# A change to a kernel

A Trainium2 kernel in raw Bass. Each change is traced through the code before it is run; then its result is given, and at the end why.

## The inputs

From the reference program:

~~~python
kernel_name = 'mk_early_fusion_d2_tok_img512_r4_6f2d3e'
~~~

The reference program's inputs, by name, type and shape:

~~~text
x: float32 [32, 1, 128, 128]
txt: float32 [32, 77, 128]
L0_tok_W1_w: float32 [128, 256]
L0_tok_W1_b: float32 [128]
L0_tok_W1_sw: float32 [128, 256]
L0_tok_W1_sb: float32 [128]
L0_tok_W2_w: float32 [128, 256]
L0_tok_W2_b: float32 [128]
L0_tok_W2_sw: float32 [128, 256]
L0_tok_W2_sb: float32 [128]
L0_tok_W3_w: float32 [128, 128]
L0_tok_W3_b: float32 [128]
L0_tok_eps_in1: float32 [256]
L0_tok_eps_out1: float32 [128]
L0_tok_eps_in2: float32 [256]
L0_tok_eps_out2: float32 [128]
L0_attn_w_qkv: float32 [384, 128]
L0_attn_w_proj: float32 [128, 128]
L0_attn_b_proj: float32 [128]
L0_ffn_gfc1_w: float32 [128, 128]
L0_ffn_gfc1_b: float32 [128]
L0_ffn_gfc2_w: float32 [8, 128]
L0_ffn_gfc2_b: float32 [8]
L0_ffn_W1: float32 [512, 128]
L0_ffn_b1: float32 [512]
L0_ffn_W2: float32 [128, 512]
L0_ffn_b2: float32 [128]
L0_ffn_ln_g: float32 [128]
L0_ffn_ln_b: float32 [128]
L0_ffn_tv_W1: float32 [8, 512, 128]
L0_ffn_tv_b1: float32 [8, 512]
L0_ffn_tv_W2: float32 [8, 128, 512]
L0_ffn_tv_b2: float32 [8, 128]
L0_ffn_tv_ln_g: float32 [8, 128]
L0_ffn_tv_ln_b: float32 [8, 128]
L1_attn_Wq: float32 [128, 128]
L1_attn_bq: float32 [128]
L1_attn_Wk: float32 [128, 128]
L1_attn_bk: float32 [128]
L1_attn_Wv: float32 [128, 128]
L1_attn_bv: float32 [128]
L1_attn_Wp: float32 [128, 128]
L1_attn_bp: float32 [128]
L1_ffn_gate_w: float32 [8, 128]
L1_ffn_biases: float32 [8]
L1_ffn_w1: float32 [8, 128, 256]
L1_ffn_w3: float32 [8, 128, 256]
L1_ffn_w2: float32 [8, 256, 128]
L1_ffn_sw1: float32 [128, 256]
L1_ffn_sw3: float32 [128, 256]
L1_ffn_sw2: float32 [256, 128]
~~~

## The kernel

This version passes the check below. Parts that the changes do not touch are left out, as marked.

~~~python
from contextlib import ExitStack
import concourse.bass as bass
from concourse import mybir
P = 128
B, NP_, NT, D = 32, 64, 77, 128
N = NP_ + NT
T = B * N
NTAIL = N - P
CH = 376
NCH = T // CH
SUB = 94
NSUB = CH // SUB
H, HD = 8, 16
KC = 40
HT = H * NTAIL
E = 8
F = 512
HID = 256
FW = F + 5
# ... lines 20 to 25 left out
AX = mybir.AxisListType.X
# ... lines 27 to 46 left out
def is_known(u):
    return isinstance(u, int)
def reuse(eng, sem, u, depth):
    if is_known(u):
        if u >= depth:
            eng.wait_ge(sem, u - depth + 1)
    else:
        eng.wait_ge(sem, u - depth + 1)
def reuse3(eng, sem, u):
    if not is_known(u) or u >= 2:
        eng.wait_ge(sem, u * 3 - 3)
def run_steps(eng, units, lag, body, head):
    total = units + lag
    rounds = (units - head) // 2
    for t in range(head):
        body(t, t % 2)
    with eng.Fori(0, rounds) as i:
        for r in range(2):
            body(i * 2 + (head + r), r)
    for t in range(head + 2 * rounds, total):
        body(t, t % 2)
def live(t, k, units):
    return not is_known(t) or 0 <= t - k < units
def early_fusion(nc, x, txt, tok, attn0, ffn, attn1, moe, const, out, stop=99):
    with ExitStack() as ctx:
        def sb(name, shape, dt=F32, scope=None):
            return (scope or ctx).enter_context(nc.sbuf_tensor(name, shape, dt))
        sems = {}
        def S(name):
            if name not in sems:
                sems[name] = ctx.enter_context(nc.semaphore(name))
            return sems[name]
        ps = [ctx.enter_context(nc.psum_tensor(f"ps{i}", [P, 512], F32)) for i in range(2)]
        ps3a = ctx.enter_context(nc.psum_tensor("ps3a", [P, 3, 512], F32))
        ps3b = ctx.enter_context(nc.psum_tensor("ps3b", [P, 3, 512], F32))
        bank = [ps[0][:, :], ps[1][:, :]] + [ps3a[:, i, :] for i in range(3)] + [ps3b[:, i, :] for i in range(3)]
        hT = sb("hT", [P, T])
        xn = sb("xn", [P, T])
# ... lines 85 to 87 left out
        pq = sb("pq", [P, 2, P])
        small = sb("small", [P, 64])
        early = ctx.enter_context(ExitStack())
        arena = sb("arena", [P, B * FW + B * F], scope=early)
        def C(name, rows=P):
            a, n = CONST[name]
            return cst[0:rows, a:a + n]
        def V(name, rows=P):
            return vec[0:rows, VEC[name]:VEC[name] + 1]
        def W(name):
            return wT[:, SLOT[name], :]
# ... lines 99 to 104 left out
        ident = C("ident")
# ... lines 106 to 117 left out
        tvln = sb("tvln", [P, 2, E], scope=early)
        used[0] = 0
        a_u = take(2 * N).rearrange("p (k n) -> p k n", k=2)
        a_x = take(2 * N).rearrange("p (k n) -> p k n", k=2)
        a_v = take(2 * 2 * P).rearrange("p (k m n) -> p k m n", k=2, m=2)
        a_e = take(2 * 2 * N).rearrange("p (k m n) -> p k m n", k=2, m=2)
        a_t = take(2 * 2 * N).rearrange("p (k m n) -> p k m n", k=2, m=2)
        a_m = take(2 * 6).rearrange("p (k m) -> p k m", k=2)
# ... lines 126 to 138 stand in the diff
        wparts = sb("wparts", [P, 2, 3 * (E + 1) * HID], F32R)
        ln_late = sb("ln_late", [P, 4, CH])
        middle = ctx.enter_context(ExitStack())
        wraw_e = sb("wraw_e", [P, 3 * (E + 1) * HID], scope=middle)
# ... lines 143 to 146 left out
        arena = sb("arena1", [P, 13000], scope=middle)
        used[0] = 0
        b_x = take(2 * N).rearrange("p (k n) -> p k n", k=2)
        b_xt = take(2 * HT).rearrange("p (k n) -> p k n", k=2)
        b_ek = take(2 * HT).rearrange("p (k n) -> p k n", k=2)
        b_q = take(2 * N).rearrange("p (k n) -> p k n", k=2)
        b_k = take(2 * N).rearrange("p (k n) -> p k n", k=2)
        b_km = take(2 * H * N).rearrange("p (k h n) -> p k h n", k=2, h=H)
        b_qm = take(2 * HT).rearrange("p (k h n) -> p k h n", k=2, h=H)
        b_v = take(2 * H * P).rearrange("p (k h n) -> p k h n", k=2, h=H)
        b_vt = take(2 * P).rearrange("p (k n) -> p k n", k=2)
        b_nm = take(2 * 9).rearrange("p (k h) -> p k h", k=2)
        b_s = take(2 * 9).rearrange("p (k h) -> p k h", k=2)
        b_r = take(2 * 9).rearrange("p (k h) -> p k h", k=2)
        b_e = take(2 * 9 * N).rearrange("p (k h n) -> p k h n", k=2, h=9)
        b_tt = take(2 * HT).rearrange("p (k n) -> p k n", k=2)
        b_et = take(2 * H * N).rearrange("p (k h n) -> p k h n", k=2, h=H)
        b_ett = take(2 * N).rearrange("p (k n) -> p k n", k=2)
        b_o = take(2 * N).rearrange("p (k n) -> p k n", k=2)
# ... lines 166 to 190 left out
        def chunk(buf, c, n=CH):
            return buf[:, bass.ds(c * n, n)]
        def sample(buf, b):
            return buf[:, bass.ds(b * N, N)]
        def meet(eng, phase):
            eng.drain().then_inc(S("phases_met"), 1)
            eng.wait_ge(S("phases_met"), 5 * (PHASES.index(phase) + 1))
        def merged_dst(w, c, s):
            if w == 0:
# ... lines 200 to 205 stand in the diff
                for half in range(2):
                    turns.append(("x", [(xq[:, t, 4 * half + i, k * P:(k + 1) * P], P) for i in range(4)],
# ... lines 208 to 219 left out
        def _(sp):
# ... lines 221 to 224 left out
            for k, n in enumerate(("1", "2")):
                sp.dma_start(wraw[:, k, :], tok[f"W{n}_w"]).then_inc(S("noise_in"), 16)
# ... lines 227 to 327 left out
        def ln_dve(dve, name):
            done = NCH * NORMS.index(name)
            ln_a = ln_early if name in ("ln1", "ln2") else ln_late
            def body(t, r):
                dve.wait_ge(S("ln_rs"), t + (done + 1))
                dve.tensor_tensor(chunk(xn, t), bank[r][:, 0:CH], ln_a[:, r, :], ALU.mult).then_inc(S("ln_out"), 1)
                if name == "lnf":
                    dve.wait_ge(S("ln_out"), t + (done + 1))
                    dve.tensor_scalar(chunk(xn, t), chunk(xn, t), V("lng"), V("lnb"), ALU.mult, ALU.add).then_inc(S("lnf_aff"), 1)
                    dve.wait_ge(S("lnf_aff"), t + 1)
                    dve.tensor_tensor(chunk(hT, t), chunk(hT, t), chunk(xn, t), ALU.add)
                if name == "lnm":
                    dve.wait_ge(S("ln_out"), t + (done + 1))
                    dve.tensor_copy(chunk(xh, t), chunk(xn, t)).then_inc(S("xh_ready"), 1)
            for t in range(NCH):
                body(t, t % 4)
        @block.gpsimd
# ... lines 345 to 352 stand in the diff
            if stop > 2:
                run_steps(pool, B, 0, stage0, 2)
            for ph in ("ln2", "ffn"):
                meet(pool, ph)
            if stop > 4:
                pool.wait_ge(S("mg_act"), 32)
# ... lines 359 to 365 stand in the diff
            step = (E + 1) * HID
            for k in range(3):
                pool.wait_ge(S("w_high"), k + 1)
                pool.tensor_tensor(wparts[:, 1, k * step:(k + 1) * step], wraw_e[:, k * step:(k + 1) * step],
                                   wparts[:, 0, k * step:(k + 1) * step].bitcast(F32), ALU.subtract)
            if stop > 6:
# ... lines 372 to 387 stand in the diff
                pool.tensor_tensor(chunk(xl, c), chunk(xn, c), chunk(xh, c).bitcast(F32), ALU.subtract)
            meet(pool, "gate")
# ... lines 390 to 402 left out
        def _(pe):
            pe.wait_ge(S("const_in"), 16)
            pe.wait_ge(S("psum_zero"), 8)
            for u, (kind, srcs, _, rows) in enumerate(turns):
# ... lines 407 to 416 left out
                for i, (src, rows) in enumerate(srcs):
                    mm = pe.transpose(bank[u % 4][:, i * rows:(i + 1) * rows], src, ident[0:rows, 0:rows])
# ... lines 419 to 424 left out
            pe.matmul(bank[4][:, 2 * P:2 * P + 1], W("Wp"), V("bv"), start=True, stop=True).then_inc(S("wprod"), 1)
            for c in range(4):
# ... lines 427 to 429 left out
                for k in range(2):
                    pe.matmul(bank[0], W("n1a" if k == 0 else "n1b"), xT[:, k, cols], start=k == 0, stop=k == 1)
                for k in range(2):
                    mm = pe.matmul(bank[1], W("n2a" if k == 0 else "n2b"), xT[:, k, cols], start=k == 0, stop=k == 1)
                mm.then_inc(S("tok_g"), 1)
# ... lines 435 to 437 left out
                pe.matmul(bank[2 + c % 2], W("W3"), tokx[:, c % 2, :], start=True, stop=True).then_inc(S("tok_y"), 1)
            meet(pe, "ln1")
            if stop > 1:
# ... lines 441 to 481 stand in the diff
            meet(pe, "ffn")
            if stop > 4:
                def gate_step(t, r):
                    reuse(pe, S("gh_done"), t, 2)
                    pe.matmul(bank[r][:, 0:GB], W("gfc1"), chunk(xn, t, GB), start=True, stop=True).then_inc(S("gh_mm"), 1)
                run_steps(pe, B // 2, 0, gate_step, 2)
                pe.wait_ge(S("gh_sum"), B // 2)
                pe.matmul(bank[2][0:E, 0:B], W("gfc2")[:, 0:E], ghm[:, :], start=True, stop=True).then_inc(S("g_mm"), 1)
                pe.wait_ge(S("g9_ready"), 2)
                pe.matmul(bank[3][0:72, 0:B], C("rep", E + 1), g9[:, 0:B], start=True, stop=True).then_inc(S("grep_mm"), 1)
                pe.wait_ge(S("tvb_in"), 64)
                for k in range(5):
                    mm = pe.matmul(bank[4][:, k * B:(k + 1) * B], tvb[:, k * P:(k + 1) * P], g9[:, 0:B], start=True, stop=True, skip_group_check=True)
                mm.then_inc(S("bm_mm"), 1)
                pe.wait_ge(S("gblk_ready"), 1)
                def merge(n, r):
                    pe.wait_ge(S(f"tv_in{r}"), n * 32 + 32)
                    for s in range(4):
                        if not (is_known(n) and n == 0):
                            pe.wait_ge(S("mg_act" if s % 2 == 0 else "mg_dve"), n * 4 + (2 * r + s // 2 - 3))
                        for k in range(2):
                            mm = pe.matmul(bank[4 * r + s][:, k * 256:(k + 1) * 256], tvc[:, r, (2 * s + k) * P:(2 * s + k + 1) * P],
# ... lines 504 to 513 left out
                def ffn_step(t, r):
                    if live(t, 0, B):
                        pe.wait_ge(S("f_w1"), t + 1)
                        reuse(pe, S("f_h_act"), t, 2)
                        reuse(pe, S("f_h_dve"), t, 2)
                        for k in range(4):
                            mm = pe.matmul(bank[2 * r + k // 2][:, (k % 2) * N:(k % 2) * N + N], wst[:, r, k * P:(k + 1) * P],
                                           sample(xn, t), start=True, stop=True, skip_group_check=True)
                        mm.then_inc(S("f_mm"), 1)
                    if live(t, 1, B):
                        q = (r - 1) % 2
                        pe.wait_ge(S("f_w2"), t)
                        pe.wait_ge(S("f_h_act"), t)
# ... lines 527 to 533 stand in the diff
            meet(pe, "lnf")
            if stop > 5:
                ln_pe(pe, "lnf")
            meet(pe, "lna")
            if stop > 6:
# ... lines 539 to 562 stand in the diff
                        if not (is_known(t) and t == 1):
                            pe.wait_ge(S("b_e_ready"), (t - 2) * 3 + (g + 1))
                        n = 3 if g < 2 else 2
                        mm = pe.matmul(ps3a[:, g, 0:n * N], b_q[:, q, 0:P], b_km[:, q, 3 * g:3 * g + n, :].rearrange("p h n -> p (h n)"), start=True, stop=True)
# ... lines 567 to 591 stand in the diff
            meet(pe, "gate")
            if stop > 8:
                def route_step(t, r):
                    if live(t, 1, NCH):
                        pe.wait_ge(S("r_sc"), t)
                        reuse(pe, S("r_s"), t - 1, 2)
                    if live(t, 0, NCH):
                        reuse(pe, S("r_sc"), t, 2)
                        pe.matmul(bank[r][0:E, 0:CH], W("gate")[:, 0:E], chunk(xn, t), start=True, stop=True).then_inc(S("r_mm"), 1)
                    if live(t, 1, NCH):
                        q = (r - 1) % 2
                        for s in range(NSUB):
                            mm = pe.transpose(bank[2 + q][0:SUB, s * E:(s + 1) * E], m_sc[0:E, q, s * SUB:(s + 1) * SUB], ident[0:E, 0:E])
                        mm.then_inc(S("r_tr"), 1)
                run_steps(pe, NCH, 1, route_step, 4)
                pe.wait_ge(S("comb"), 1)
                for c in range(NCH):
                    if c >= 4:
                        pe.wait_ge(S("ct"), c - 3)
                    for s in range(NSUB):
                        mm = pe.transpose(bank[4 + c % 4][0:KC, s * SUB:(s + 1) * SUB], m_c40[0:SUB, c * NSUB + s, :], ident[0:SUB, 0:SUB])
                    mm.then_inc(S("ct_tr"), 1)
            meet(pe, "moe")
            if stop > 8:
                pe.sem_inc(S("m_tr"), 1)
                pe.sem_inc(S("m_y"), 3)
                def turn_out(cb):
                    pe.wait_ge(S("cb_taken"), cb + 1)
                    for s in range(NSUB):
                        mm = pe.transpose(bank[7][0:SUB, s * P:(s + 1) * P], m_f[:, s * SUB:(s + 1) * SUB], ident)
# ... lines 622 to 661 left out
        def _(act):
# ... lines 663 to 675 left out
            for u, (kind, srcs, dst, rows) in enumerate(turns):
                if u % 2 == 0:
                    act.wait_ge(S("turned"), u + 1)
                    act.copy(dst, bank[u % 4][:, 0:len(srcs) * rows].rearrange("p (a b) -> p a b", a=len(srcs))).then_inc(S("turned_act"), 1)
            act.wait_ge(S("wprod"), 1)
            act.copy(pq[:, :, :], bank[4][:, 0:2 * P].rearrange("p (a b) -> p a b", a=2)).then_inc(S("pq_ready"), 1)
            act.activation(V("bpn"), bank[4][:, 2 * P:2 * P + 1], ACT.Identity, bias=V("bp")).then_inc(S("pq_ready"), 1)
# ... lines 683 to 687 left out
            if stop > 1:
                ln_act(act, "ln1")
            meet(act, "attn0")
            def attn0_step(t, r):
                if live(t, 0, B):
                    act.wait_ge(S("a_u_done"), t + 1)
                    reuse(act, S("a_s_done"), t, 2)
                    act.copy(a_u[:, r, :], bank[0][:, 0:N]).then_inc(S("a_u_ready"), 1)
                if live(t, 1, B):
                    q = (r - 1) % 2
                    act.wait_ge(S("a_m_ready"), t)
                    reuse(act, S("a_t_done"), t - 1, 2)
# ... lines 700 to 711 stand in the diff
            meet(act, "ffn")
            if stop > 4:
                def gate_step(t, r):
                    act.wait_ge(S("gh_mm"), t + 1)
                    reuse(act, S("gh_sum"), t, 2)
                    act.activation(hbuf[:, r, 0:2, :].rearrange("p a n -> p (a n)"), bank[r][:, 0:GB], ACT.Relu, bias=V("gfc1_b")).then_inc(S("gh_done"), 1)
                run_steps(act, B // 2, 0, gate_step, 2)
                for w in range(2):
                    with act.Fori(4 * w, 4 * w + 4) as n:
                        for r in range(2):
                            for s in (0, 2):
                                act.wait_ge(S("mg_mm"), n * 8 + (4 * r + s + 1))
                                act.copy(merged_dst(w, n * 2 + (r - 8 * w), s),
                                         bank[4 * r + s].rearrange("p (g j b) -> p g j b", g=2, j=8)).then_inc(S("mg_act"), 1)
                act.wait_ge(S("bm_copied"), 1)
                act.wait_ge(S("mg_act"), 32)
                act.wait_ge(S("mg_dve"), 32)
# ... lines 729 to 742 stand in the diff
                ln_act(act, "lnf")
            meet(act, "lna")
            if stop > 6:
# ... lines 746 to 761 stand in the diff
                    for h in range(9):
                        if h % 3 == 0:
                            act.wait_ge(S("b_nm_ready"), (t - 1) * 3 + (h // 3 + 1))
                        rows = P if h < 8 else HT
                        ins = act.activation(b_e[0:rows, q, h, :], ps3a[0:rows, h // 3, (h % 3) * N:(h % 3) * N + N], ACT.Exp,
                                             bias=b_nm[0:rows, q, h:h + 1], accum_out=b_s[0:rows, q, h:h + 1])
# ... lines 768 to 774 stand in the diff
            meet(act, "gate")
            if stop > 8:
                def route_step(t, r):
                    act.wait_ge(S("r_mm"), t + 1)
                    reuse(act, S("r_tr"), t, 2)
                    act.copy(m_sc[0:E, r, :], bank[r][0:E, 0:CH]).then_inc(S("r_sc"), 1)
                run_steps(act, NCH, 0, route_step, 2)
# ... lines 782 to 784 left out
                for c in range(NCH):
                    act.wait_ge(S("ct_tr"), c + 1)
                    act.copy(m_ct[0:KC, c * CH:(c + 1) * CH], bank[4 + c % 4][0:KC, 0:CH]).then_inc(S("ct"), 1)
            meet(act, "moe")
            if stop > 8:
                act.sem_inc(S("cb_taken"), 1)
                def out_act(n):
                    act.wait_ge(S("m_tr"), n + 1)
                    act.wait_ge(S("stored"), n * 16)
                    act.copy(m_o[0:SUB], bank[7][0:SUB].rearrange("p (s d) -> p s d", s=NSUB)).then_inc(S("out_copied"), 1)
# ... lines 795 to 821 left out
        def _(dve):
# ... lines 823 to 845 left out
            dve.tensor_scalar(W("Wp"), W("Wp"), D ** -0.5, None, ALU.mult).then_inc(S("wp_scaled"), 1)
# ... lines 847 to 854 left out
            for c in range(4):
# ... lines 856 to 874 left out
                dve.scalar_tensor_tensor(hT[:, 8 * c * N:(8 * c + 8) * N].rearrange("p (b n) -> p b n", n=N)[:, :, 0:NP_],
                                         bank[2 + c % 2].rearrange("p (b n) -> p b n", n=NP_), V("W3_b"),
                                         C("pos").unsqueeze(1).to_broadcast([P, 8, NP_]), ALU.add, ALU.add).then_inc(S("tok_h"), 1)
# ... lines 878 to 881 left out
            def attn0_step(t, r):
                if live(t, 2, B):
                    dve.wait_ge(S("a_e_ready"), t - 1)
                    dve.reciprocal(a_m[:, r, 4:5], a_m[:, r, 2:3]).then_inc(S("a_r"), 1)
                    dve.reciprocal(a_m[0:NTAIL, r, 5:6], a_m[0:NTAIL, r, 3:4]).then_inc(S("a_rt"), 1)
                    dve.wait_ge(S("a_r"), t - 1)
                    dve.tensor_scalar(a_e[:, r, 0, :], a_e[:, r, 0, :], a_m[:, r, 4:5], None, ALU.mult)
                    dve.wait_ge(S("a_rt"), t - 1)
                    dve.tensor_scalar(a_e[0:NTAIL, r, 1, :], a_e[0:NTAIL, r, 1, :], a_m[0:NTAIL, r, 5:6], None, ALU.mult).then_inc(S("a_a_ready"), 1)
                if live(t, 1, B):
                    q = (r - 1) % 2
                    dve.wait_ge(S("a_s_done"), t)
                    reuse(dve, S("a_e_ready"), t - 1, 2)
# ... lines 895 to 910 stand in the diff
            meet(dve, "ffn")
            if stop > 4:
                def gate_step(t, r):
                    dve.wait_ge(S("gh_done"), t + 1)
                    dve.tensor_reduce(ghm[:, bass.ds(t * 2, 2)], hbuf[:, r, 0:2, :], AX, ALU.add).then_inc(S("gh_sum"), 1)
                run_steps(dve, B // 2, 0, gate_step, 2)
# ... lines 917 to 919 left out
                dve.wait_ge(S("g9_ready"), 1)
                dve.tensor_scalar(g9[0:E, 0:B], bank[2][0:E, 0:B], 1.0 / N, g9[0:E, B:B + 1], ALU.mult, ALU.add).then_inc(S("g9_ready"), 1)
# ... lines 922 to 928 stand in the diff
                for w in range(2):
                    with dve.Fori(4 * w, 4 * w + 4) as n:
# ... lines 931 to 937 left out
                def ffn_step(t, r):
                    if live(t, 0, B):
# ... lines 940 to 951 stand in the diff
                ln_dve(dve, "lnf")
            meet(dve, "lna")
# ... lines 954 to 956 left out
                dve.tensor_copy(wparts[:, 0, k * step:(k + 1) * step], wraw_e[:, k * step:(k + 1) * step]).then_inc(S("w_high"), 1)
            if stop > 6:
# ... lines 959 to 1010 stand in the diff
            meet(dve, "gate")
            if stop > 8:
                dve.wait_ge(S("bias_in"), 16)
                def route_step(t, r):
                    dve.wait_ge(S("r_tr"), t + 1)
                    dve.tensor_copy(m_s[0:SUB, bass.ds(t * NSUB, NSUB), :], bank[2 + r][0:SUB, 0:NSUB * E].rearrange("p (s e) -> p s e", e=E)).then_inc(S("r_s"), 1)
                run_steps(dve, NCH, 0, route_step, 2)
                dve.wait_ge(S("r_s"), NCH)
                dve.tensor_copy(selr[0:KC, :], C("select", KC))
                count = [0]
                def chain(ins):
                    count[0] += 1
                    ins.then_inc(S("router"), 1)
# ... lines 1024 to 1093 left out
def diagonal(values, r):
    v = values[:, r].rearrange("p h n -> p (h n)")
    return bass.AP(v.tensor, v.offset, [v.ap[0], [P + HD, H], [1, HD]])
# ... lines 1097 to 1143 left out
~~~

## The check

Each version is built for the chip and then run in the instruction-level simulator with its race detector on. The run must end, and the outputs must be finite and agree with the reference within bounds. A version can fail by a data race, a semaphore race, a deadlock, NaN or inf, wrong values, a read of memory that it has not written, or a refusal by the build. The simulator fills memory that was never written with NaN and refuses most reads of bytes that still belong to an earlier tile.

## Change 1, to the kernel above

~~~diff
--- before.py
+++ after.py
@@ -126,13 +126,13 @@
         used[0] = 0
         w1m = take(B * FW).rearrange("p (b f) -> p b f", b=B)
         w2m = take(B * F).rearrange("p (b f) -> p b f", b=B)
-        tvc = sb("tvc", [72, 2, 1024], scope=early)
+        tvc = sb("tvc", [P, 2, 1024], scope=early)
         tvb = sb("tvb", [E + 1, F + D], scope=early)
         g9 = sb("g9", [E + 1, B + 1], scope=early)
-        gblk = sb("gblk", [72, 8, B], scope=early)
+        gblk = sb("gblk", [P, 8, B], scope=early)
         gcol = sb("gcol", [72, B], scope=early)
         ghm = sb("ghm", [P, B], scope=early)
-        wst = sb("wst", [P, 2, FW + F], scope=early)
+        wst = sb("wst", [P, 2, 2 * F], scope=early)
         hbuf = sb("hbuf", [P, 2, 4, N], scope=early)
         ln_early = wst[:, :, :].rearrange("p k n -> p (k n)")[:, 0:4 * CH].rearrange("p (k n) -> p k n", k=4)
         early.close()
@@ -200,6 +200,8 @@
                 return w1m[:, :, 0:F].rearrange("p b (j g) -> p g j b", j=8)[:, bass.ds(c * 8 + 2 * s, 2)]
             v = w2m[:, :, :].rearrange("p b (k j g) -> p g k j b", k=4, j=8)
             return v[:, bass.ds(c * 2 + s // 2, 1), 2 * (s % 2):2 * (s % 2) + 2].rearrange("p a k j b -> p (a k) j b")
+        def merged_bias(b, k):
+            return w1m[:, bass.ds(b, 1), F + k]
         turns = []
         for t in range(2):
             for k in range(2):
@@ -345,8 +347,10 @@
         def _(pool):
             pool.memset(V("eps"), LN_EPS).then_inc(S("eps_set"), 1)
             pool.memset(g9[:, B:B + 1], 1.0).then_inc(S("g9_ones"), 1)
-            for ph in ("ln1", "attn0"):
-                meet(pool, ph)
+            meet(pool, "ln1")
+            pool.memset(tvc[64:P, :, :], 0.0).then_inc(S("tvc_zero"), 1)
+            pool.memset(gblk[64:P, :, :], 0.0).then_inc(S("tvc_zero"), 1)
+            meet(pool, "attn0")
             def stage0(t, r):
                 reuse(pool, S("a_v_done"), t, 2)
                 pool.tensor_copy(a_x[:, r, :], sample(xn, t)).then_inc(S("a_x_ready"), 1)
@@ -359,7 +363,7 @@
                 pool.wait_ge(S("mg_dve"), 32)
                 def stage_w(t, r):
                     reuse(pool, S("f_y"), t, 2)
-                    pool.tensor_copy(wst[:, r, FW:FW + F], w2m[:, bass.ds(t, 1), :].rearrange("p a f -> p (a f)")).then_inc(S("f_w2"), 1)
+                    pool.tensor_copy(wst[:, r, F:2 * F], w2m[:, bass.ds(t, 1), :].rearrange("p a f -> p (a f)")).then_inc(S("f_w2"), 1)
                 run_steps(pool, B, 0, stage_w, 2)
             meet(pool, "lnf")
             meet(pool, "lna")
@@ -372,16 +376,19 @@
                 pool.memset(b_v[:, :, :, :], 0.0).then_inc(S("b_v_zero"), 1)
             meet(pool, "attn1")
             def masked_keys(t, r):
-                reuse(pool, S("b_v_done"), t, 2)
-                pool.tensor_copy(b_x[:, r, :], sample(xn, t))
-                pool.tensor_copy(b_xt[:, r, :].rearrange("p (h n) -> p h n", h=H),
-                                 xn[:, bass.ds(t * N + P, NTAIL)].unsqueeze(1).to_broadcast([P, H, NTAIL])).then_inc(S("b_x_ready"), 1)
-                pool.wait_ge(S("b_k_ready"), t + 1)
-                reuse3(pool, S("b_s_done"), t)
-                pool.tensor_tensor(b_km[:, r], b_k[:, r, :].unsqueeze(1).to_broadcast([P, H, N]),
-                                   C("hmask").unsqueeze(2).to_broadcast([P, H, N]), ALU.mult).then_inc(S("b_km_ready"), 1)
+                if live(t, 0, B):
+                    pool.wait_ge(S("b_k_ready"), t + 1)
+                    reuse3(pool, S("b_s_done"), t)
+                    pool.tensor_tensor(b_km[:, r], b_k[:, r, :].unsqueeze(1).to_broadcast([P, H, N]),
+                                       C("hmask").unsqueeze(2).to_broadcast([P, H, N]), ALU.mult).then_inc(S("b_km_ready"), 1)
+                if live(t, 1, B):
+                    q = (r - 1) % 2
+                    reuse(pool, S("b_v_done"), t - 1, 2)
+                    pool.tensor_copy(b_x[:, q, :], sample(xn, t - 1))
+                    pool.tensor_copy(b_xt[:, q, :].rearrange("p (h n) -> p h n", h=H),
+                                     xn[:, bass.ds((t - 1) * N + P, NTAIL)].unsqueeze(1).to_broadcast([P, H, NTAIL])).then_inc(S("b_x_ready"), 1)
             if stop > 6:
-                run_steps(pool, B, 0, masked_keys, 2)
+                run_steps(pool, B, 1, masked_keys, 4)
             meet(pool, "lnm")
             for c in range(NCH if stop > 7 else 0):
                 pool.wait_ge(S("xh_ready"), c + 1)
@@ -441,41 +448,39 @@
                 ln_pe(pe, "ln1")
             meet(pe, "attn0")
             def attn0_step(t, r):
+                q = (r - 1) % 2
                 if live(t, 0, B):
                     reuse(pe, S("a_u_ready"), t, 1)
                     pe.matmul(bank[0][:, 0:N], pq[:, 0, :], sample(xn, t), start=True, stop=True).then_inc(S("a_u_done"), 1)
-                if live(t, 2, B):
-                    q = r
-                    pe.wait_ge(S("a_a_ready"), t - 1)
-                    reuse(pe, S("a_t_ready"), t - 2, 2)
+                if live(t, 3, B):
+                    pe.wait_ge(S("a_a_ready"), t - 2)
+                    reuse(pe, S("a_t_ready"), t - 3, 2)
                     tp = bank[5 + q]
                     pe.transpose(tp[:, 0:P], a_e[:, q, 0, 0:P], ident)
                     pe.transpose(tp[:, P:N], a_e[0:NTAIL, q, 1, 0:P], ident[0:NTAIL, 0:NTAIL])
                     pe.transpose(tp[0:NTAIL, N:N + P], a_e[:, q, 0, P:N], ident)
                     pe.transpose(tp[0:NTAIL, N + P:2 * N], a_e[0:NTAIL, q, 1, P:N], ident[0:NTAIL, 0:NTAIL]).then_inc(S("a_t_done"), 1)
                 if live(t, 1, B):
-                    q = (r - 1) % 2
                     pe.wait_ge(S("a_u_ready"), t)
                     reuse(pe, S("a_e_ready"), t - 1, 2)
                     sc = bank[1 + q]
                     pe.matmul(sc[:, 0:N], a_u[:, q, 0:P], sample(xn, t - 1), start=True, stop=True)
                     pe.matmul(sc[0:NTAIL, N:2 * N], a_u[:, q, P:N], sample(xn, t - 1), start=True, stop=True, skip_group_check=True).then_inc(S("a_s_done"), 1)
-                if live(t, 2, B):
-                    pe.wait_ge(S("a_x_ready"), t - 1)
-                    reuse(pe, S("a_v_ready"), t - 2, 1)
-                    pe.matmul(bank[7][:, 0:P], a_x[:, r, 0:P], pq[:, 1, :], start=True, stop=True)
-                    pe.matmul(bank[7][0:NTAIL, P:2 * P], a_x[:, r, P:N], pq[:, 1, :], start=True, stop=True, skip_group_check=True).then_inc(S("a_v_done"), 1)
                 if live(t, 3, B):
-                    q = (r - 3) % 2
-                    pe.wait_ge(S("a_v_ready"), t - 2)
-                    pe.wait_ge(S("a_t_ready"), t - 2)
-                    reuse(pe, S("a_h"), t - 3, 2)
-                    o = bank[3 + q][:, 0:N]
-                    pe.matmul(o, W("v0"), sample(xn, t - 3), start=True, stop=False)
-                    pe.matmul(o, a_v[:, q, 0, :], a_t[:, q, 0, :], start=False, stop=False)
-                    pe.matmul(o, a_v[0:NTAIL, q, 1, :], a_t[0:NTAIL, q, 1, :], start=False, stop=True).then_inc(S("a_o_done"), 1)
+                    pe.wait_ge(S("a_x_ready"), t - 2)
+                    reuse(pe, S("a_v_ready"), t - 3, 1)
+                    pe.matmul(bank[7][:, 0:P], a_x[:, q, 0:P], pq[:, 1, :], start=True, stop=True)
+                    pe.matmul(bank[7][0:NTAIL, P:2 * P], a_x[:, q, P:N], pq[:, 1, :], start=True, stop=True, skip_group_check=True).then_inc(S("a_v_done"), 1)
+                if live(t, 4, B):
+                    pe.wait_ge(S("a_v_ready"), t - 3)
+                    pe.wait_ge(S("a_t_ready"), t - 3)
+                    reuse(pe, S("a_h"), t - 4, 2)
+                    o = bank[3 + r][:, 0:N]
+                    pe.matmul(o, W("v0"), sample(xn, t - 4), start=True, stop=False)
+                    pe.matmul(o, a_v[:, r, 0, :], a_t[:, r, 0, :], start=False, stop=False)
+                    pe.matmul(o, a_v[0:NTAIL, r, 1, :], a_t[0:NTAIL, r, 1, :], start=False, stop=True).then_inc(S("a_o_done"), 1)
             if stop > 2:
-                run_steps(pe, B, 3, attn0_step, 6)
+                run_steps(pe, B, 4, attn0_step, 6)
             meet(pe, "ln2")
             if stop > 3:
                 ln_pe(pe, "ln2")
@@ -527,7 +532,7 @@
                         pe.wait_ge(S("f_h_dve"), t)
                         reuse(pe, S("f_res"), t - 1, 2)
                         for k in range(4):
-                            mm = pe.matmul(bank[4 + q][:, 0:N], wst[:, q, FW + k * P:FW + (k + 1) * P], hbuf[:, q, k, :],
+                            mm = pe.matmul(bank[4 + q][:, 0:N], wst[:, q, F + k * P:F + (k + 1) * P], hbuf[:, q, k, :],
                                            start=k == 0, stop=k == 3)
                         mm.then_inc(S("f_y"), 1)
                 run_steps(pe, B, 1, ffn_step, 4)
@@ -539,24 +544,33 @@
                 ln_pe(pe, "lna")
             meet(pe, "attn1")
             def attn1_step(t, r):
+                q = (r - 1) % 2
                 if live(t, 0, B):
-                    reuse(pe, S("b_vm_ready"), t, 1)
+                    reuse(pe, S("b_vm_ready"), t - 2, 1)
                     xs = sample(xn, t)
                     pe.matmul(bank[0][:, 0:N], W("Wq"), xs, start=True, stop=True)
                     pe.matmul(bank[0][:, N:2 * N], W("Wk"), xs, start=True, stop=True, skip_group_check=True).then_inc(S("b_qk_done"), 1)
-                if live(t, 2, B):
-                    pe.wait_ge(S("b_en_ready"), t - 1)
-                    pe.wait_ge(S("b_tt_ready"), t - 1)
-                    reuse(pe, S("b_et_act"), t - 2, 1)
-                    reuse(pe, S("b_et_dve"), t - 2, 1)
-                    ee = b_e[:, r]
+                if live(t, 4, B):
+                    pe.wait_ge(S("b_o_ready"), t - 3)
+                    pe.matmul(bank[1][:, 256:256 + N], W("Wp"), b_o[:, r, :], start=True, stop=True).then_inc(S("b_y_done"), 1)
+                if live(t, 3, B):
+                    pe.wait_ge(S("b_en_ready"), t - 2)
+                    pe.wait_ge(S("b_tt_ready"), t - 2)
+                    reuse(pe, S("b_et_act"), t - 3, 1)
+                    reuse(pe, S("b_et_dve"), t - 3, 1)
+                    ee = b_e[:, q]
                     for h in range(H):
                         pe.transpose(bank[5 + h // 4][:, (h % 4) * P:(h % 4) * P + P], ee[:, h, 0:P], ident)
                     pe.transpose(bank[7][:, 0:HT], ee[0:HT, 8, 0:P], ident[0:HT, 0:HT])
-                    pe.transpose(bank[7][0:HT, HT:HT + P], b_ek[:, r, :], ident)
-                    pe.matmul(bank[7][0:HT, HT + P:HT + N], b_tt[0:HT, r, :], C("dsel", HT), start=True, stop=True, skip_group_check=True).then_inc(S("b_t_done"), 1)
+                    pe.transpose(bank[7][0:HT, HT:HT + P], b_ek[:, q, :], ident)
+                    pe.matmul(bank[7][0:HT, HT + P:HT + N], b_tt[0:HT, q, :], C("dsel", HT), start=True, stop=True, skip_group_check=True).then_inc(S("b_t_done"), 1)
+                if live(t, 2, B):
+                    pe.wait_ge(S("b_x_ready"), t - 1)
+                    pe.wait_ge(S("b_k_ready"), min(t + 1, B) if is_known(t) else t + 1)
+                    pe.matmul(bank[0][:, 0:P], b_x[:, r, 0:P], W("Wv"), start=True, stop=True)
+                    pe.matmul(bank[0][0:HT, P:2 * P], b_xt[:, r, :], W("Wv"),
+                              start=True, stop=True, skip_group_check=True).then_inc(S("b_v_done"), 1)
                 if live(t, 1, B):
-                    q = (r - 1) % 2
                     pe.wait_ge(S("b_km_ready"), t)
                     pe.wait_ge(S("b_qm_ready"), t)
                     for g in range(3):
@@ -567,25 +581,17 @@
                         if g == 2:
                             mm = pe.matmul(ps3a[0:HT, 2, 2 * N:3 * N], b_qm[:, q].rearrange("p h n -> p (h n)"), b_k[:, q, :], start=True, stop=True, skip_group_check=True)
                         mm.then_inc(S("b_s_done"), 1)
-                if live(t, 2, B):
-                    pe.wait_ge(S("b_et_act"), t - 1)
-                    pe.wait_ge(S("b_et_dve"), t - 1)
-                    reuse(pe, S("b_h"), t - 2, 1)
+                if live(t, 3, B):
+                    pe.wait_ge(S("b_et_act"), t - 2)
+                    pe.wait_ge(S("b_et_dve"), t - 2)
+                    pe.wait_ge(S("b_vm_ready"), t - 2)
+                    reuse(pe, S("b_h"), t - 3, 1)
                     o = bank[1][:, 0:N]
                     for h in range(H):
-                        pe.matmul(o, b_v[:, r, h, :], b_et[:, r, h, :], start=h == 0, stop=False)
-                    pe.matmul(o, b_vt[0:HT, r, :], b_ett[0:HT, r, :], start=False, stop=True).then_inc(S("b_o_done"), 1)
-                if live(t, 0, B):
-                    pe.wait_ge(S("b_x_ready"), t + 1)
-                    pe.wait_ge(S("b_k_ready"), t + 1)
-                    pe.matmul(bank[0][:, 0:P], b_x[:, r, 0:P], W("Wv"), start=True, stop=True)
-                    pe.matmul(bank[0][0:HT, P:2 * P], b_xt[:, r, :], W("Wv"),
-                              start=True, stop=True, skip_group_check=True).then_inc(S("b_v_done"), 1)
-                if live(t, 2, B):
-                    pe.wait_ge(S("b_o_ready"), t - 1)
-                    pe.matmul(bank[1][:, 256:256 + N], W("Wp"), b_o[:, r, :], start=True, stop=True).then_inc(S("b_y_done"), 1)
+                        pe.matmul(o, b_v[:, q, h, :], b_et[:, q, h, :], start=h == 0, stop=False)
+                    pe.matmul(o, b_vt[0:HT, q, :], b_ett[0:HT, q, :], start=False, stop=True).then_inc(S("b_o_done"), 1)
             if stop > 6:
-                run_steps(pe, B, 2, attn1_step, 4)
+                run_steps(pe, B, 4, attn1_step, 6)
             meet(pe, "lnm")
             if stop > 7:
                 ln_pe(pe, "lnm")
@@ -700,12 +706,12 @@
                     act.activation(a_e[:, q, 0, :], bank[1 + q][:, 0:N], ACT.Exp, bias=a_m[:, q, 0:1], scale=D ** -0.5, accum_out=a_m[:, q, 2:3])
                     act.activation(a_e[0:NTAIL, q, 1, :], bank[1 + q][0:NTAIL, N:2 * N], ACT.Exp, bias=a_m[0:NTAIL, q, 1:2], scale=D ** -0.5,
                                    accum_out=a_m[0:NTAIL, q, 3:4]).then_inc(S("a_e_ready"), 1)
-                if live(t, 2, B):
-                    act.wait_ge(S("a_v_done"), t - 1)
-                    reuse(act, S("a_o_done"), t - 2, 2)
-                    act.copy(a_v[:, r].rearrange("p m n -> p (m n)"), bank[7][:, 0:2 * P]).then_inc(S("a_v_ready"), 1)
+                if live(t, 3, B):
+                    act.wait_ge(S("a_v_done"), t - 2)
+                    reuse(act, S("a_o_done"), t - 3, 2)
+                    act.copy(a_v[:, (r - 3) % 2].rearrange("p m n -> p (m n)"), bank[7][:, 0:2 * P]).then_inc(S("a_v_ready"), 1)
             if stop > 2:
-                run_steps(act, B, 2, attn0_step, 4)
+                run_steps(act, B, 3, attn0_step, 4)
             meet(act, "ln2")
             if stop > 3:
                 ln_act(act, "ln2")
@@ -729,14 +735,13 @@
                 def ffn_step(t, r):
                     if live(t, 0, B):
                         reuse(act, S("f_mm"), t, 2)
-                        reuse(act, S("f_res"), t, 2)
-                        act.copy(wst[:, r, 0:FW], w1m[:, bass.ds(t, 1), :].rearrange("p a f -> p (a f)")).then_inc(S("f_w1"), 1)
+                        act.copy(wst[:, r, 0:F], w1m[:, bass.ds(t, 1), 0:F].rearrange("p a f -> p (a f)")).then_inc(S("f_w1"), 1)
                     if live(t, 1, B):
                         q = (r - 1) % 2
                         act.wait_ge(S("f_mm"), t)
                         reuse(act, S("f_y"), t - 1, 2)
-                        act.activation(hbuf[:, q, 0, :], bank[2 * q][:, 0:N], ACT.Relu, bias=wst[:, q, F:F + 1])
-                        act.activation(hbuf[:, q, 1, :], bank[2 * q][:, N:2 * N], ACT.Relu, bias=wst[:, q, F + 1:F + 2]).then_inc(S("f_h_act"), 1)
+                        act.activation(hbuf[:, q, 0, :], bank[2 * q][:, 0:N], ACT.Relu, bias=merged_bias(t - 1, 0))
+                        act.activation(hbuf[:, q, 1, :], bank[2 * q][:, N:2 * N], ACT.Relu, bias=merged_bias(t - 1, 1)).then_inc(S("f_h_act"), 1)
                 run_steps(act, B, 1, ffn_step, 4)
             meet(act, "lnf")
             if stop > 5:
@@ -746,16 +751,16 @@
                 ln_act(act, "lna")
             meet(act, "attn1")
             def attn1_step(t, r):
-                if live(t, 2, B):
-                    act.wait_ge(S("b_t_done"), t - 1)
-                    reuse(act, S("b_o_done"), t - 2, 2)
-                    act.copy(b_et[:, r, 0:4, 0:P], bank[5].rearrange("p (h n) -> p h n", h=4)).then_inc(S("b_et_act"), 1)
                 if live(t, 0, B):
                     act.wait_ge(S("b_qk_done"), t + 1)
                     reuse3(act, S("b_s_done"), t)
                     act.activation(b_q[:, r, :], bank[0][:, 0:N], ACT.Identity, bias=V("bq")).then_inc(S("b_q_ready"), 1)
                     reuse(act, S("b_km_ready"), t, 2)
                     act.activation(b_k[:, r, :], bank[0][:, N:2 * N], ACT.Identity, bias=V("bk")).then_inc(S("b_k_ready"), 1)
+                if live(t, 3, B):
+                    act.wait_ge(S("b_t_done"), t - 2)
+                    reuse(act, S("b_o_done"), t - 3, 2)
+                    act.copy(b_et[:, (r - 3) % 2, 0:4, 0:P], bank[5].rearrange("p (h n) -> p h n", h=4)).then_inc(S("b_et_act"), 1)
                 if live(t, 1, B):
                     q = (r - 1) % 2
                     reuse(act, S("b_t_done"), t - 1, 2)
@@ -768,7 +773,7 @@
                         if h % 3 == 2:
                             ins.then_inc(S("b_e_ready"), 1)
             if stop > 6:
-                run_steps(act, B, 2, attn1_step, 4)
+                run_steps(act, B, 3, attn1_step, 4)
             meet(act, "lnm")
             if stop > 7:
                 ln_act(act, "lnm")
@@ -895,16 +900,16 @@
                     dve.tensor_reduce(a_m[:, q, 0:2], bank[1 + q][:, 0:2 * N].rearrange("p (a n) -> p a n", a=2), AX, ALU.max, negate=True).then_inc(S("a_mx"), 1)
                     dve.wait_ge(S("a_mx"), t)
                     dve.tensor_scalar(a_m[:, q, 0:2], a_m[:, q, 0:2], D ** -0.5, None, ALU.mult).then_inc(S("a_m_ready"), 1)
-                if live(t, 2, B):
-                    dve.wait_ge(S("a_t_done"), t - 1)
-                    reuse(dve, S("a_o_done"), t - 2, 2)
-                    dve.tensor_copy(a_t[:, r].rearrange("p m n -> p (m n)"), bank[5 + r][:, 0:2 * N]).then_inc(S("a_t_ready"), 1)
                 if live(t, 3, B):
                     q = (r - 3) % 2
-                    dve.wait_ge(S("a_o_done"), t - 2)
-                    dve.scalar_tensor_tensor(sample(hT, t - 3), bank[3 + q][:, 0:N], V("b_proj"), sample(hT, t - 3), ALU.add, ALU.add).then_inc(S("a_h"), 1)
+                    dve.wait_ge(S("a_t_done"), t - 2)
+                    reuse(dve, S("a_o_done"), t - 3, 2)
+                    dve.tensor_copy(a_t[:, q].rearrange("p m n -> p (m n)"), bank[5 + q][:, 0:2 * N]).then_inc(S("a_t_ready"), 1)
+                if live(t, 4, B):
+                    dve.wait_ge(S("a_o_done"), t - 3)
+                    dve.scalar_tensor_tensor(sample(hT, t - 4), bank[3 + r][:, 0:N], V("b_proj"), sample(hT, t - 4), ALU.add, ALU.add).then_inc(S("a_h"), 1)
             if stop > 2:
-                run_steps(dve, B, 3, attn0_step, 6)
+                run_steps(dve, B, 4, attn0_step, 6)
             meet(dve, "ln2")
             if stop > 3:
                 ln_dve(dve, "ln2")
@@ -922,7 +927,7 @@
                 dve.wait_ge(S("grep_mm"), 1)
                 dve.tensor_copy(gcol[:, :], bank[3][0:72, 0:B]).then_inc(S("gcol_ready"), 1)
                 dve.wait_ge(S("gcol_ready"), 1)
-                dve.tensor_tensor(gblk[:, :, :], gcol[:, :].unsqueeze(1).to_broadcast([72, 8, B]),
+                dve.tensor_tensor(gblk[0:72, :, :], gcol[:, :].unsqueeze(1).to_broadcast([72, 8, B]),
                                   C("jmask", 72).unsqueeze(2).to_broadcast([72, 8, B]), ALU.mult).then_inc(S("gblk_ready"), 1)
                 dve.wait_ge(S("bm_mm"), 1)
                 dve.tensor_copy(w1m[:, :, F:F + 5].rearrange("p b k -> p k b"), bank[4][:, 0:5 * B].rearrange("p (k b) -> p k b", k=5)).then_inc(S("bm_copied"), 1)
@@ -940,12 +945,12 @@
                         dve.wait_ge(S("f_mm"), t + 1)
                         reuse(dve, S("f_y"), t, 2)
                         for k in (2, 3):
-                            ins = dve.tensor_scalar(hbuf[:, r, k, :], bank[2 * r + 1][:, (k - 2) * N:(k - 1) * N], wst[:, r, F + k:F + k + 1], 0.0, ALU.add, ALU.max)
+                            ins = dve.tensor_scalar(hbuf[:, r, k, :], bank[2 * r + 1][:, (k - 2) * N:(k - 1) * N], merged_bias(t, k), 0.0, ALU.add, ALU.max)
                         ins.then_inc(S("f_h_dve"), 1)
                     if live(t, 1, B):
                         q = (r - 1) % 2
                         dve.wait_ge(S("f_y"), t)
-                        dve.scalar_tensor_tensor(sample(xn, t - 1), bank[4 + q][:, 0:N], wst[:, q, F + 4:F + 5], sample(xn, t - 1), ALU.add, ALU.add).then_inc(S("f_res"), 1)
+                        dve.scalar_tensor_tensor(sample(xn, t - 1), bank[4 + q][:, 0:N], merged_bias(t - 1, 4), sample(xn, t - 1), ALU.add, ALU.add).then_inc(S("f_res"), 1)
                 run_steps(dve, B, 1, ffn_step, 4)
             meet(dve, "lnf")
             if stop > 5:
@@ -959,52 +964,49 @@
                 ln_dve(dve, "lna")
             meet(dve, "attn1")
             def attn1_step(t, r):
+                q = (r - 1) % 2
                 if live(t, 2, B):
-                    dve.wait_ge(S("b_t_done"), t - 1)
+                    dve.wait_ge(S("b_e_ready"), t * 3 - 3)
+                    dve.reciprocal(b_r[:, r, 0:8], b_s[:, r, 0:8]).then_inc(S("b_r1"), 1)
+                    dve.reciprocal(b_r[0:HT, r, 8:9], b_s[0:HT, r, 8:9]).then_inc(S("b_r2"), 1)
+                    dve.wait_ge(S("b_r1"), t - 1)
+                    dve.tensor_tensor(b_ek[:, r, :].rearrange("p (h n) -> p h n", h=H), b_e[:, r, 0:8, P:N], b_r[:, r, 0:8].unsqueeze(2).to_broadcast([P, H, NTAIL]), ALU.mult)
+                    dve.tensor_tensor(b_e[:, r, 0:8, 0:P], b_e[:, r, 0:8, 0:P], b_r[:, r, 0:8].unsqueeze(2).to_broadcast([P, H, P]), ALU.mult)
+                    dve.wait_ge(S("b_r2"), t - 1)
+                    dve.tensor_scalar(b_e[0:HT, r, 8, :], b_e[0:HT, r, 8, :], b_r[0:HT, r, 8:9], None, ALU.mult).then_inc(S("b_en_ready"), 1)
+                    dve.wait_ge(S("b_en_ready"), t - 1)
+                    dve.tensor_tensor(b_tt[0:HT, r, :].rearrange("p (h n) -> p h n", h=H), b_e[0:HT, r, 8, P:N].unsqueeze(1).to_broadcast([HT, H, NTAIL]),
+                                      C("tmask", HT).rearrange("p (h n) -> p h n", h=H), ALU.mult).then_inc(S("b_tt_ready"), 1)
+                if live(t, 4, B):
+                    dve.wait_ge(S("b_y_done"), t - 3)
+                    dve.scalar_tensor_tensor(sample(hT, t - 4), bank[1][:, 256:256 + N], V("bpn"), sample(hT, t - 4), ALU.add, ALU.add).then_inc(S("b_h"), 1)
+                if live(t, 3, B):
+                    dve.wait_ge(S("b_t_done"), t - 2)
+                    reuse(dve, S("b_o_done"), t - 3, 2)
+                    dve.tensor_copy(b_et[:, q, 4:8, 0:P], bank[6].rearrange("p (h n) -> p h n", h=4))
+                    dve.tensor_copy(b_et[:, q, :, P:N], bank[7][:, 0:HT].rearrange("p (h n) -> p h n", h=H))
+                    dve.tensor_copy(b_ett[0:HT, q, :], bank[7][0:HT, HT:HT + N]).then_inc(S("b_et_dve"), 1)
+                if live(t, 2, B):
+                    dve.wait_ge(S("b_v_done"), t - 1)
                     reuse(dve, S("b_o_done"), t - 2, 2)
-                    dve.tensor_copy(b_et[:, r, 4:8, 0:P], bank[6].rearrange("p (h n) -> p h n", h=4))
-                    dve.tensor_copy(b_et[:, r, :, P:N], bank[7][:, 0:HT].rearrange("p (h n) -> p h n", h=H))
-                    dve.tensor_copy(b_ett[0:HT, r, :], bank[7][0:HT, HT:HT + N]).then_inc(S("b_et_dve"), 1)
+                    dve.tensor_copy(diagonal(b_v, r), bank[0][:, 0:P].rearrange("p (h d) -> p h d", h=H))
+                    dve.tensor_tensor(b_vt[0:HT, r, :], bank[0][0:HT, P:2 * P], C("vmask", HT), ALU.mult).then_inc(S("b_vm_ready"), 1)
+                if live(t, 1, B):
+                    for g in range(3):
+                        dve.wait_ge(S("b_s_done"), (t - 1) * 3 + (g + 1))
+                        dve.tensor_reduce(b_nm[:, q, 3 * g:3 * g + 3], ps3a[:, g, 0:3 * N].rearrange("p (h n) -> p h n", h=3), AX, ALU.max, negate=True).then_inc(S("b_nm_ready"), 1)
                 if live(t, 0, B):
                     dve.wait_ge(S("b_q_ready"), t + 1)
                     reuse3(dve, S("b_s_done"), t)
                     dve.tensor_tensor(b_qm[:, r], b_q[:, r, P:N].unsqueeze(1).to_broadcast([P, H, NTAIL]),
                                       C("hmask").unsqueeze(2).to_broadcast([P, H, NTAIL]), ALU.mult).then_inc(S("b_qm_ready"), 1)
-                if live(t, 1, B):
-                    q = (r - 1) % 2
-                    for g in range(3):
-                        dve.wait_ge(S("b_s_done"), (t - 1) * 3 + (g + 1))
-                        if g == 0:
-                            reuse(dve, S("b_en_ready"), t - 1, 2)
-                        dve.tensor_reduce(b_nm[:, q, 3 * g:3 * g + 3], ps3a[:, g, 0:3 * N].rearrange("p (h n) -> p h n", h=3), AX, ALU.max, negate=True).then_inc(S("b_nm_ready"), 1)
-                if live(t, 2, B):
-                    dve.wait_ge(S("b_o_done"), t - 1)
-                    reuse(dve, S("b_y_done"), t - 2, 2)
-                    dve.tensor_copy(b_o[:, r, :], bank[1][:, 0:N]).then_inc(S("b_o_ready"), 1)
-                if live(t, 0, B):
-                    dve.wait_ge(S("b_v_done"), t + 1)
-                    reuse(dve, S("b_o_done"), t, 2)
-                    dve.tensor_copy(diagonal(b_v, r), bank[0][:, 0:P].rearrange("p (h d) -> p h d", h=H))
-                    dve.tensor_tensor(b_vt[0:HT, r, :], bank[0][0:HT, P:2 * P], C("vmask", HT), ALU.mult).then_inc(S("b_vm_ready"), 1)
-                if live(t, 2, B):
-                    dve.wait_ge(S("b_y_done"), t - 1)
-                    dve.scalar_tensor_tensor(sample(hT, t - 2), bank[1][:, 256:256 + N], V("bpn"), sample(hT, t - 2), ALU.add, ALU.add).then_inc(S("b_h"), 1)
-                if live(t, 1, B):
-                    q = (r - 1) % 2
-                    dve.wait_ge(S("b_e_ready"), (t - 1) * 3 + 3)
-                    dve.reciprocal(b_r[:, q, 0:8], b_s[:, q, 0:8]).then_inc(S("b_r1"), 1)
-                    dve.reciprocal(b_r[0:HT, q, 8:9], b_s[0:HT, q, 8:9]).then_inc(S("b_r2"), 1)
-                    dve.wait_ge(S("b_r1"), t)
-                    dve.tensor_tensor(b_ek[:, q, :].rearrange("p (h n) -> p h n", h=H), b_e[:, q, 0:8, P:N], b_r[:, q, 0:8].unsqueeze(2).to_broadcast([P, H, NTAIL]), ALU.mult)
-                    dve.tensor_tensor(b_e[:, q, 0:8, 0:P], b_e[:, q, 0:8, 0:P], b_r[:, q, 0:8].unsqueeze(2).to_broadcast([P, H, P]), ALU.mult)
-                    dve.wait_ge(S("b_r2"), t)
-                    dve.tensor_scalar(b_e[0:HT, q, 8, :], b_e[0:HT, q, 8, :], b_r[0:HT, q, 8:9], None, ALU.mult).then_inc(S("b_en_ready"), 1)
-                    dve.wait_ge(S("b_en_ready"), t)
-                    dve.tensor_tensor(b_tt[0:HT, q, :].rearrange("p (h n) -> p h n", h=H), b_e[0:HT, q, 8, P:N].unsqueeze(1).to_broadcast([HT, H, NTAIL]),
-                                      C("tmask", HT).rearrange("p (h n) -> p h n", h=H), ALU.mult).then_inc(S("b_tt_ready"), 1)
+                if live(t, 3, B):
+                    dve.wait_ge(S("b_o_done"), t - 2)
+                    reuse(dve, S("b_y_done"), t - 3, 2)
+                    dve.tensor_copy(b_o[:, q, :], bank[1][:, 0:N]).then_inc(S("b_o_ready"), 1)
             if stop > 6:
                 dve.wait_ge(S("b_v_zero"), 1)
-                run_steps(dve, B, 2, attn1_step, 4)
+                run_steps(dve, B, 4, attn1_step, 6)
             meet(dve, "lnm")
             if stop > 7:
                 ln_dve(dve, "lnm")
~~~

### Trace

1. The diff, in order.
   - `tvc` and `gblk` go from 72 to 128 partitions. `wst` shrinks from 1029 to 1024 floats per slot.
   - `merged_bias(b, k)` returns `w1m[:, bass.ds(b, 1), F + k]`.
   - Pool: memsets of `tvc[64:P]` and `gblk[64:P]` between `ln1` and `attn0`, incrementing `tvc_zero`. `stage_w` writes `wst` at F. `masked_keys` is split into lags 0 and 1.
   - PE attn0: transposes and V move from lag 2 to 3, output from 3 to 4. PE ffn: second weights at F.
   - PE attn1: QK lag 0, S lag 1, V lag 0 to 2, T and O lag 2 to 3, Y lag 2 to 4. Banks 0 to 7.
   - ACT: matching lags. ffn loses `reuse(act, S("f_res"), t, 2)`.
   - DVE: matching lags, `gblk[0:72]`, and `merged_bias` in place of the `wst` columns.

2. Space and ranges. The per-partition bytes of `tvc` and `gblk` do not change, and `wst` loses 40 bytes. `ln_early` takes 4*376 = 1504 of 2048 floats, so it fits. The last weight slice ends at F + 4*128 = 1024, the end of the slot.

3. Are the new rows of `tvc` and `gblk` written before the merge matmul? Pool clears 64 to 127 and passes `meet(pool, "attn0")`, whose `drain()` increments `phases_met`. PE reads after `meet(pe, "ffn")`. DVE writes `gblk[0:72]` in ffn, later than the clear. The DMA into `tvc` is in left-out lines, so its order against rows 64 to 71 cannot be read.

4. FFN biases. Does anything read `w1m[..., F+k]` too early? DVE writes those columns with `bm_copied`. ACT waits on `bm_copied` before incrementing `f_w1`; PE waits on `f_w1` before `f_mm`; both bias readers wait on `f_mm`. The dropped `f_res` wait guarded a copied bias column that no longer exists, and columns 0:F keep `reuse(act, S("f_mm"), t, 2)`. `merged_bias` has shape [128, 1]. Closed.

5. Attn0 loop bounds. PE: head 6, rounds 13, dynamic trips 6 to 31, tail 32 to 35. ACT: head 4, dynamic 4 to 31, tail 32 to 34. Every stage is live in the dynamic range.

6. Attn0 middle trip, t=10.
   - PE transposes sample 7 after `a_a_ready` >= 8, into bank 6, freed by `a_t_ready` >= 6.
   - S(9) goes to bank 2 after `a_e_ready` >= 8, so exp(7) has read it.
   - V(7) overwrites bank 7 after `a_v_ready` >= 7.
   - O(6) waits for `a_v_ready` >= 7, `a_t_ready` >= 7 and `a_h` >= 5.
   - ACT exp(9) overwrites `a_e` slot 1 after `a_t_done` >= 8, which is T(7) in the same PE step, ahead of S(9).
   - T(7) needs normalization from DVE step 9, which needs exp(7) from ACT step 8. No cycle.

7. Attn1 bank 0 in a middle trip, t=10. It holds QK in columns 0:282 and V in 0:256. QK(10) waits for `b_vm_ready` >= 8, so V(7), issued in PE step 9, is evacuated. V(7) in turn waited for `b_k_ready` >= 10, so QK(9) was read. V(8) in step 10 waits for `b_k_ready` >= 11. The steady loop is protected, but the guard on QK(t-1) runs through the V stage of step t-1.

8. The tail. At t=33 V(31) overwrites V(30) with `b_k_ready` capped at 32 and no QK stage live. Is V(30) evacuated? Y(29) comes first in the same PE step and waits for `b_o_ready` >= 30. DVE issues that b_o(29) copy last in its step 32, after vm(30). The Trainium skill describes VectorE's queue as strict FIFO, and its page on two Vector instructions covers start order; the kernel elsewhere lets one increment cover the preceding reads. At t=32, Y(28) waits for b_o(28), behind vm(29). Closed.

9. The head: does QK(1) have a guard against ACT's reading of QK(0)? `run_steps(pe, B, 4, attn1_step, 6)` calls t=0..5 with Python integers. At t=0 only `live(t, 0, B)` holds: PE writes bank 0 columns 0:282 and increments `b_qk_done` to 1. Nothing else runs in step 0, because V(0) is now at lag 2.

10. At t=1 the first statement is `reuse(pe, S("b_vm_ready"), t - 2, 1)`, with u = -1. `is_known(-1)` is true and `-1 >= 1` is false, so no wait is issued. PE goes straight to `pe.matmul(bank[0][:, 0:N], W("Wq"), xs, ...)` for sample 1. Meanwhile ACT at t=0 has waited for `b_qk_done` >= 1 and runs `act.activation(b_q[:, r, :], bank[0][:, 0:N], ...)` and then the read of `bank[0][:, N:2 * N]`.

11. Can some other wait order them? The waits on `b_km_ready` and `b_qm_ready` belong to S(0), later in PE step 1. `meet(pe, "attn1")` precedes both sides. The removed block held `pe.wait_ge(S("b_k_ready"), t + 1)` at lag 0, which at t=0 was a wait for 1 before anything of step 1. That wait is now under `live(t, 2, B)`, first executed at t=2. Nothing orders QK(1) after the reads of QK(0).

12. t=2 repeats it: u = 0, `0 >= 1` is false, and the only waits of step 1 are `b_km_ready` >= 1, `b_qm_ready` >= 1 and `b_e_ready`-free score stages, so QK(2) can overwrite QK(1) before `b_k_ready` reaches 2. At t=3, V(0) of step 2 has waited for `b_k_ready` >= 3 and the pipeline is closed again. The Trainium skill's PSUM page says a TensorE write against a ScalarE read of one bank and quadrant is a collision and that bank use must be guarded by semaphore.

13. Weighing. Attn0, the FFN biases and the attn1 steady state and tail hold. The missing order at attn1 steps 1 and 2 exists on every schedule: PE writes PSUM bank 0 with no wait on ACT's pending reads. It could also give wrong values, but the race detector should see the unordered accesses first. The residual doubts, the `tvc` DMA and register-offset bias operands, rank lower. The forecast is a data race on bank 0.

Verdict before the run: it fails with a data race (chance of passing: 4 in 100).

### Result

The version failed with a data race.

~~~text
PsumBankConflict: PSUM bank conflict (core 0): Activation READ(ps0) and the earlier PE WRITE(ps0) both use PSUM bank 0, partitions 0-31, and nothing orders them: the earlier instruction is PE instruction #994 and engine Activation is only synchronized with PE instructions through #992.
Prior Instruction I-1329 :  PE Matmult out=[dt.float32@ps0_set+141:[[512, 128], [1, 141]]] in=[dt.float32@xn_set+141:[[4512, 128], [1, 141]], dt.float32@wT_set+640:[[2048, 128], [1, 128]]] start_tensor_calc=True stop_tensor_calc=True tile_size=(128, 128) tile_position=(0, 0)  update:S[b_qk_done]++1
Current Instruction I-3139 : ACT Activation wait:S[b_qk_done]>=1 out=[dt.float32@arena1_set+698:[[13000, 128], [1, 141]]] in=[dt.float32@ps0_set:[[512, 128], [1, 141]], dt.float32@vec_set+12:[[28, 128], [1, 1]], 1, 0] func=ActivationFunctionType.Identity  update:S[b_q_ready]++1
~~~

## Trying a fix

Steps 10 to 12 found it: the PE write I-1329 is QK(1), reading xn at offset 141, and the ACT read I-3139 is QK(0)'s, waiting only for b_qk_done >= 1. QK(t) needs b_k_ready >= t first; a wait there also covers steps 1 and 2.

~~~diff
--- before.py
+++ after.py
@@ -547,4 +547,5 @@
                 q = (r - 1) % 2
                 if live(t, 0, B):
+                    reuse(pe, S("b_k_ready"), t, 1)
                     reuse(pe, S("b_vm_ready"), t - 2, 1)
                     xs = sample(xn, t)
~~~

At t=1 and t=2 PE now waits for b_k_ready >= 1 and 2, so ACT has read both halves of bank 0. From t=3 the earlier V stage already waited for that count. ACT's k(t-1) waits for QK(t-1), for scores up to S(t-3) and for `b_km_ready` >= t - 2, all of which rest on earlier PE steps, so no cycle forms. A hidden fault in the shifted attn1 stages remains possible, chiefly V(30) and V(31), whose order rests on b_o_ready; the queue order makes it unlikely. Chance of passing: 88 in 100.

The patched version passed the check.

With this one wait added the whole kernel passes, so the wait removes the race that the message reports. This is shown in the simulator only, as the patched version was not run on a chip. It cures the fault and keeps every lag of the change. From t=3 the wait adds no order, because the V stage of the step before has already waited for the same count of `b_k_ready`.

## Why change 1 failed

Two engines that touch one PSUM bank in the same 32-partition quadrant need an order, even at disjoint columns. The message applies that rule, and the Trainium skill's PSUM page gives it. Before the change, V of the same step waited for `b_k_ready` >= t + 1 ahead of the next QK. By that page the overlap raises `PSUM_COLLISION` and can return wrong data, so a chip is exposed too.

The trace in hindsight. The forecast was right, by the real cause. Steps 9 to 11 decided it, and step 12's second case, t=2 with u = 0, is recounted as correct; the repair covers both.

Step 4's "both bias readers wait on `f_mm`" holds for the two engines, ACT and DVE, but is loose for the statements: of the four that use `merged_bias`, the residual one, `merged_bias(t - 1, 4)`, has its own wait on `f_y`, which follows `f_mm`; the conclusion stands.

Step 3 left the `tvc` DMA order to unprinted lines. The patched version keeps that code and the `merged_bias` operands, so the check accepts them.

To carry over. When a pipeline stage is moved to a later lag, list the waits it carried for other stages sharing its buffers or its PSUM bank, and run the head steps by hand, where a `reuse` with a shifted index issues no wait.
